# A change to a kernel

A Trainium2 kernel in Tile. Each change is traced through the code before it is run; then its result is given, and at the end why.

## The inputs

From the reference program:

~~~python
kernel_name = 'mk_adj_resnorm_d2_adj_64_d89787'
def setup_inputs(seed: int = 0):
    np.random.seed(seed)
    _w = jnp.asarray
    def _rec_inputs():
        import jax
        import jax.numpy as jnp
        _gk = jax.random.key(seed)
        x = -0.0002928 + 1 * jax.random.normal(jax.random.fold_in(_gk, 1), (8, 2048, 64), jnp.float32)
        _a = jax.random.bernoulli(jax.random.fold_in(_gk, 2), 0.00195312, (2048, 2048))
        _a = jnp.logical_or(_a, jnp.swapaxes(_a, -1, -2))
        _a = jnp.logical_or(_a, jnp.eye(2048, dtype=bool))
        _af = _a.astype(jnp.float32)
        _af = _af / jnp.maximum(_af.sum(-1, keepdims=True), 1.0)
        adj = _af
        return x, adj
    x, adj = _rec_inputs()
    def _L0_gnn_setup():
        import jax, jax.numpy as jnp
        import numpy as np
        key = jax.random.key(seed)
        ks = jax.random.split(key, 5)
        B, N, IN, OUT, K, D = (32, 2048, 64, 64, 3, 16)
        x = jax.random.normal(ks[0], (B, N, IN), dtype=jnp.float32)
        A = jax.random.uniform(ks[1], (N, N), dtype=jnp.float32)
        A = A / jnp.sum(A, axis=-1, keepdims=True)
        embedding = jax.random.normal(ks[2], (N, D), dtype=jnp.float32) * 0.3
        weight = jax.random.normal(ks[3], (D, K, IN, OUT), dtype=jnp.float32) * 0.1
        bias = jax.random.normal(ks[4], (D, OUT), dtype=jnp.float32) * 0.1
        return {'x': x, 'A': A, 'embedding': embedding, 'weight': weight, 'bias': bias}
    _L0_gnn_all = _L0_gnn_setup()
    _L0_gnn_in = {k: v for k, v in _L0_gnn_all.items() if k in ('embedding', 'weight', 'bias', )}
    del _L0_gnn_all
    def _L1_gnn_setup():
        import jax, jax.numpy as jnp
        import numpy as np
        B, N, IN_SIZE, K, OUT = (32, 2048, 64, 2, 64)
        NUM_MATRICES = 2 * K + 1
        key = jax.random.key(seed)
        k1, k2, k3, k4 = jax.random.split(key, 4)
        inputs_and_state = jax.random.normal(k1, (B, N, IN_SIZE), dtype=jnp.float32)
        support0 = jax.random.uniform(k2, (N, N), dtype=jnp.float32) / N
        support1 = jax.random.uniform(k3, (N, N), dtype=jnp.float32) / N
        fan_in, fan_out = (IN_SIZE * NUM_MATRICES, OUT)
        std = 1.414 * np.sqrt(2.0 / (fan_in + fan_out))
        weight = jax.random.normal(k4, (fan_in, fan_out), dtype=jnp.float32) * std
        bias = jnp.zeros((OUT,), dtype=jnp.float32)
        return {'inputs_and_state': inputs_and_state, 'support0': support0, 'support1': support1, 'weight': weight, 'bias': bias}
    _L1_gnn_all = _L1_gnn_setup()
    _L1_gnn_in = {k: v for k, v in _L1_gnn_all.items() if k in ('weight', 'bias', )}
    del _L1_gnn_all
    return {
        "x": x,
        "adj": adj,
        "L0_gnn_embedding": _L0_gnn_in["embedding"],
        "L0_gnn_weight": _L0_gnn_in["weight"],
        "L0_gnn_bias": _L0_gnn_in["bias"],
        "L1_gnn_weight": _L1_gnn_in["weight"],
        "L1_gnn_bias": _L1_gnn_in["bias"],
    }
~~~

## The kernel

This version passes the check below. Parts that the changes do not touch are left out, as marked.

~~~python
from contextlib import ExitStack
import concourse.bass as bass
import concourse.tile as tile
from concourse import mybir
from concourse.masks import make_identity
from concourse._compat import with_exitstack
F32 = mybir.dt.float32
F32R = mybir.dt.float32r
I32 = mybir.dt.int32
AF = mybir.ActivationFunctionType
ALU = mybir.AluOpType
AX = mybir.AxisListType
PSUM = bass.MemoryType.PSUM
P = 128
B, N, C = 8, 2048, 64
NT = N // P
D = 16
# ... lines 18 to 25 stand in the diff
    h, j = divmod(t, NT // 2)
    return adj[h, :, :, j * P : (j + 1) * P].rearrange("k m n -> m k n")
@with_exitstack
def pattern(
    ctx: ExitStack,
    tc: tile.TileContext,
    x: bass.AP,
    xT: bass.AP,
    adj: bass.AP,
    diag: bass.AP,
    rcols: bass.AP,
    bias: bass.AP,
    pack: bass.AP,
    w0: bass.AP,
    out: bass.AP,
    flag: bass.AP,
):
    nc = tc.nc
    def pool(stack, name, bufs, **kw):
        return stack.enter_context(tc.tile_pool(name=name, bufs=bufs, **kw))
    keep = pool(ctx, "fkeep", 1)
    work = pool(ctx, "fwork", 2)
# ... lines 48 to 56 stand in the diff
    work2 = pool(layer0, "fwork2", 2)
    def bank(name):
        return psum.tile([P, 2, 512], F32, tag="ps", name=name)
    z0 = [z0pool.tile([P, B * C], F32, tag=f"z0_{k}", name=f"z0_{k}") for k in range(NT)]
    z1 = keep.tile([P, NT, B * C], F32, tag="z1", name="z1")
    z2 = keep.tile([P, NT, B * C], F32, tag="z2", name="z2")
    z = [z0, [z1[:, t, :] for t in range(NT)], [z2[:, t, :] for t in range(NT)]]
    def bc(s, t):
# ... lines 65 to 75 stand in the diff
    ebias = const.tile([P, NT, C], F32, tag="ebias", name="ebias")
    w = [const.tile([P, D, C], F32, tag=f"w{k}", name=f"w{k}") for k in range(3)]
    v = const.tile([P, 3, C], F32, tag="v", name="v")
# ... lines 79 to 88 stand in the diff
        nc.vector.memset(idle, 0.0)
        for _ in range(WARM):
            nc.tensor.matmul(pb[0][:, 0, :], lhsT=idle[:, :P], rhs=idle[:, P:], start=True, stop=True)
        nc.vector.memset(eps, EPS)
        nc.vector.memset(part, 1.0 / C)
        make_identity(nc, ident)
        for j in range(4):
            for g in range(4):
                q = slice(32 * g, 32 * g + D)
                nc.tensor.matmul(
                    pb[g // 2][:, g % 2, j * C : (j + 1) * C], lhsT=eT[q, j * P : (j + 1) * P], rhs=b0_sb[q],
                    start=True, stop=True, tile_position=(32 * g, 0),
                )
        for h in range(2):
# ... lines 103 to 183 stand in the diff
                nc.tensor.transpose(pt[:, h, j * C : (j + 1) * C], src[q, 2 * j * C : 2 * (j + 1) * C], ident[q, q])
        tt = work2.tile([P, B // 2, P], F32, tag=tag, name=tag)
        nc.scalar.copy(
            tt.rearrange("p j (h n) -> p h j n", h=2), pt[:, :, : B // 2 * C].rearrange("p h (j n) -> p h j n", n=C)
        )
        return tt
    def wide(c):
        return c.unsqueeze(2).to_broadcast([P, B, C])
    def rsqrt(ss):
        def col(name):
            return work.tile(list(ss.shape), F32, tag=f"{name}{ss.shape[1]}", name=name)
        va = col("ln_v")
        nc.vector.scalar_tensor_tensor(va, ss, 1.0 / C, eps.to_broadcast(list(ss.shape)), ALU.mult, ALU.add)
        sd = col("ln_sd")
        nc.scalar.activation(sd, ss, AF.Sqrt, bias=eps, scale=1.0 / C)
        r0 = col("ln_r0")
        nc.vector.reciprocal(r0, sd)
        q = col("ln_q")
        nc.vector.scalar_tensor_tensor(q, r0, -0.5, r0, ALU.mult, ALU.mult)
        nc.vector.tensor_tensor(q, q, va, ALU.mult)
        r = col("ln_r")
        nc.vector.scalar_tensor_tensor(r, q, 1.5, r0, ALU.add, ALU.mult)
        return r
    def square_sums(src, to):
        sq = work.tile([P, B, C], F32, tag="ln_sq", name="sq")
        nc.scalar.activation(sq, src, AF.Square)
        nc.vector.tensor_reduce(to, sq, AX.X, ALU.add)
    def layernorm(src):
        s = work.tile([P, B], F32, tag="ln_s", name="s")
        nc.vector.tensor_reduce(s, src, AX.X, ALU.add)
        nc.vector.tensor_tensor(s, s, part, ALU.mult)
        xc = xcpool.tile([P, B, C], F32, tag="ln_xc", name="xc")
        nc.gpsimd.tensor_tensor(xc, src, wide(s), ALU.subtract)
        ss = work.tile([P, B], F32, tag="ln_ss", name="ss")
        square_sums(xc, ss)
        nc.gpsimd.tensor_tensor(xc, xc, wide(rsqrt(ss)), ALU.mult)
        return xc
    def store(t, r):
        got = xcpool.tile([P, B, C], F32, tag="ln_xc", name="got")
        nc.gpsimd.tensor_tensor(got, bc(2, t), wide(r), ALU.mult)
        nc.scalar.dma_start(out=out[t], in_=got)
    def mix0(t, tt, between):
        acc = work.tile([P, B, C], F32, tag="acc", name="acc")
        for g in range(2):
            part = acc[:, 4 * g : 4 * g + 4, :]
            nc.gpsimd.tensor_tensor(
                part.rearrange("p (j i) c -> p j i c", j=2),
                bc(0, t)[:, 4 * g : 4 * g + 4, :].rearrange("p (i j) c -> p j i c", j=2),
# ... lines 232 to 238 stand in the diff
                for i in range(2):
                    for k in range(3):
                        for j in range(2):
                            q = slice(j * C, (j + 1) * C)
                            nc.tensor.matmul(
                                pm[:, j, i], lhsT=tt[k][q, 2 * g + i, :], rhs=w[k][q, ds, :],
                                start=(k == 0), stop=(k == 2),
                            )
                for d in range(DG):
                    dd = dg * DG + d
                    nc.vector.scalar_tensor_tensor(
# ... lines 250 to 258 stand in the diff
                    nc.tensor.matmul(
                        pm[:, j, i * 3 * C : (i + 1) * 3 * C], lhsT=hT[q, 2 * g + i, :], rhs=v[q],
                        start=True, stop=True,
                    )
            got = pm[:, :, : 6 * C].rearrange("p j (i k c) -> p j i k c", i=2, k=3)
            bs = slice(4 * g, 4 * g + 4)
            for s in range(2):
                nc.scalar.copy(bc(s, t)[:, bs, :].rearrange("p (i j) c -> p j i c", j=2), got[:, :, :, 2 - s, :])
            nc.vector.tensor_tensor(
                bc(2, t)[:, bs, :].rearrange("p (i j) c -> p j i c", j=2), got[:, :, :, 0, :],
# ... lines 269 to 362 stand in the diff
            if t + 1 < NT:
                done["tt"] = operands(t + 1)
        new = t, mix0(t, tt, between)
        tt = done.get("tt")
# ... lines 367 to 375 stand in the diff
        return c
    def check():
        zeros = work.tile([P, NT], F32, tag="zeros", name="zeros")
        nc.vector.tensor_scalar(zeros, rcol, 0.0, None, ALU.is_equal)
        bad = work.tile([P, 1], F32, tag="bad", name="bad")
        nc.vector.tensor_tensor(bad, count("n_nz", nonzero), count("n_eq", equal), ALU.not_equal)
        nc.vector.tensor_add(bad, bad, count("n_0", zeros))
        ones = work.tile([P, 1], F32, tag="ones", name="ones")
        nc.vector.memset(ones, 1.0)
# ... lines 385 to 417 stand in the diff
            for i in range(8):
                k = 8 * c + i
                add_block([a], s[:, i, :], hls[k], k == 0, k == NT - 1)
# ... lines 421 to 427 stand in the diff
            if t == 11:
                late_values["scales"] = rsqrt(sums.rearrange("p t b -> p (t b)"))
# ... lines 430 to 442 stand in the diff
@with_exitstack
def general(
    ctx: ExitStack,
    tc: tile.TileContext,
    x: bass.AP,
    adj: bass.AP,
    bias: bass.AP,
    pack: bass.AP,
    w0: bass.AP,
    out: bass.AP,
):
    nc = tc.nc
    const = ctx.enter_context(tc.tile_pool(name="const", bufs=1))
    zpool = ctx.enter_context(tc.tile_pool(name="z", bufs=1))
    work = ctx.enter_context(tc.tile_pool(name="work", bufs=2))
    apool = ctx.enter_context(tc.tile_pool(name="adj", bufs=SLOTS))
    ps_hop = ctx.enter_context(tc.tile_pool(name="ps_hop", bufs=2, space=PSUM))
    ps_tp = ctx.enter_context(tc.tile_pool(name="ps_tp", bufs=2, space=PSUM))
    ps_mix = ctx.enter_context(tc.tile_pool(name="ps_mix", bufs=2, space=PSUM))
    z = [zpool.tile([P, 2, B, C], F32, tag=f"z{t}", name=f"z{t}") for t in range(NT)]
    ident = const.tile([P, P], F32, tag="ident", name="ident")
    make_identity(nc, ident)
    emb_sb = const.tile([P, NT, D], F32, tag="emb", name="emb_sb")
    ebias = const.tile([P, NT, C], F32, tag="ebias", name="ebias")
    w = [const.tile([P, D, C], F32, tag=f"w{k}", name=f"w{k}") for k in range(3)]
    v = const.tile([P, 3, C], F32, tag="v", name="v")
    bias1 = const.tile([P, C], F32, tag="bias1", name="bias1")
    def load_constants():
        nc.gpsimd.dma_start(out=emb_sb, in_=pack[:, : NT * D].rearrange("p (t d) -> p t d", d=D))
        b0_sb = work.tile([D, C], F32, tag="ln_xc", name="b0_sb")
        nc.gpsimd.dma_start(out=b0_sb, in_=bias[0:D, N // 4 :])
        for g in range(4):
            eT = work.tile([D, N // 4], F32, tag="acc", name=f"eT{g}")
            nc.gpsimd.dma_start(out=eT, in_=bias[32 * g : 32 * g + D, : N // 4])
# ... lines 477 to 482 left out
        wl = work.tile([P, 5, C], F32, tag="ln_sq", name="wl")
        nc.gpsimd.dma_start(
            out=wl, in_=pack[:, NT * D + C :].rearrange("p (k o) -> p k o", k=5)
        )
        w24 = work.tile([P, C], F32, tag="x2", name="w24")
        nc.vector.tensor_add(w24, wl[:, 2, :], wl[:, 4, :])
        nc.vector.tensor_sub(v[:, 0, :], wl[:, 0, :], w24)
        for h in range(2):
            q = slice(h * C, (h + 1) * C)
            nc.vector.tensor_add(v[q, 0, :], v[q, 0, :], ident[q, q])
        nc.vector.tensor_add(v[:, 1, :], wl[:, 1, :], wl[:, 3, :])
        nc.vector.tensor_scalar_mul(v[:, 2, :], w24, 2.0)
        nc.gpsimd.dma_start(out=bias1, in_=pack[:, NT * D : NT * D + C])
    blocks = {}
    def load_block(t, tag):
        a = apool.tile([P, NT, P], F32, tag="a", name=f"a{t}_{tag}")
        nc.sync.dma_start(out=a, in_=rows(adj, t))
# ... lines 500 to 505 left out
    def hop(t, src, ks):
        ph = ps_hop.tile([P, B, C], F32, tag="hop", name="ph")
        for j, k in enumerate(ks):
            nc.tensor.matmul(ph, lhsT=blocks[t][:, k, :], rhs=src(k), start=(j == 0), stop=(j == NT - 1))
        return ph
    def first_sums(slabs):
        accs = [ps_hop.tile([P, B, C], F32, tag="hop", name="ph") for _ in range(2)]
        accs += [ps_tp.tile([P, B, C], F32, tag="tp", name="pt") for _ in range(2)]
        for _ in range(2):
            pm = ps_mix.tile([P, 2, B, C], F32, tag="mix", name="pm")
            accs += [pm[:, 0], pm[:, 1]]
        for k in range(NT):
            for t in range(FIRST):
                nc.tensor.matmul(
                    accs[t], lhsT=slabs[k][:, t, :], rhs=z[k][:, 0], start=(k == 0), stop=(k == NT - 1)
                )
        for t in range(FIRST):
            nc.scalar.copy(z[t][:, 1], accs[t])
    def transpose(src, tag):
        tt = work.tile([P, B // 2, P], F32, tag=tag, name=tag)
        pt = ps_tp.tile([P, B // 2, P], F32, tag="tp", name="pt")
        for j in range(B // 2):
            nc.tensor.transpose(pt[:, j, :], src[:, 2 * j : 2 * j + 2, :], ident)
        nc.scalar.copy(tt, pt)
        return tt
    def layernorm(src):
        def col(name):
            return work.tile([P, B], F32, tag=name, name=name)
        def wide(c):
            return c.unsqueeze(2).to_broadcast([P, B, C])
        s = col("ln_s")
        nc.vector.tensor_reduce(s, src, AX.X, ALU.add)
        nm = col("ln_nm")
        nc.vector.tensor_scalar_mul(nm, s, -1.0 / C)
        xc = work.tile([P, B, C], F32, tag="ln_xc", name="xc")
        nc.gpsimd.tensor_tensor(xc, src, wide(nm), ALU.add)
        sq = work.tile([P, B, C], F32, tag="ln_sq", name="sq")
        nc.scalar.activation(sq, xc, AF.Square)
        ss = col("ln_ss")
        nc.vector.tensor_reduce(ss, sq, AX.X, ALU.add)
        va = col("ln_v")
        nc.vector.tensor_scalar(va, ss, 1.0 / C, EPS, ALU.mult, ALU.add)
# ... lines 548 to 554 left out
        nc.vector.tensor_scalar(q, q, -0.5, 1.5, ALU.mult, ALU.add)
        r = col("ln_r")
        nc.vector.tensor_mul(r, r0, q)
        nc.gpsimd.tensor_tensor(xc, xc, wide(r), ALU.mult)
        return xc
    def mix0(t, tt):
        acc = work.tile([P, B, C], F32, tag="acc", name="acc")
        for g in range(2):
            part = acc[:, 4 * g : 4 * g + 4, :]
            nc.gpsimd.tensor_tensor(
                part.rearrange("p (j i) c -> p j i c", j=2),
                z[t][:, 0, 4 * g : 4 * g + 4, :].rearrange("p (i j) c -> p j i c", j=2),
                ebias[:, t : t + 1, :].unsqueeze(1).to_broadcast([P, 2, 2, C]), ALU.add,
            )
            for dg in range(D // DG):
                ds = slice(dg * DG, (dg + 1) * DG)
                pm = ps_mix.tile([P, 2, 2, DG, C], F32, tag="mix", name="pm")
                for i in range(2):
                    for k in range(3):
                        for j in range(2):
                            q = slice(j * C, (j + 1) * C)
                            nc.tensor.matmul(
                                pm[:, j, i], lhsT=tt[k][q, 2 * g + i, :], rhs=w[k][q, ds, :],
# ... lines 578 to 585 left out
    def project(t, h, u):
        hT = transpose(h, "hT")
        for g in range(2):
            pm = ps_mix.tile([P, 2, 512], F32, tag="mix", name="pu")
            for i in range(2):
                for j in range(2):
                    q = slice(j * C, (j + 1) * C)
                    nc.tensor.matmul(
                        pm[:, j, i * 3 * C : (i + 1) * 3 * C], lhsT=hT[q, 2 * g + i, :], rhs=v[q],
                        start=True, stop=True,
                    )
            got = pm[:, :, : 6 * C].rearrange("p j (i k c) -> p j i k c", i=2, k=3)
            bs = slice(4 * g, 4 * g + 4)
            for k in range(2):
                nc.scalar.copy(u[t][:, k, bs, :].rearrange("p (i j) c -> p j i c", j=2), got[:, :, :, 2 - k, :])
            nc.vector.tensor_tensor(
                z[t][:, 0, bs, :].rearrange("p (i j) c -> p j i c", j=2), got[:, :, :, 0, :],
                bias1.unsqueeze(1).unsqueeze(1).to_broadcast([P, 2, 2, C]), ALU.add,
            )
    ks = list(range(NT))
    with tc.tile_pool(name="slab", bufs=1) as spool:
        slabs = []
        for k in range(NT):
            nc.scalar.dma_start(out=z[k][:, 0], in_=x[k])
            slabs.append(spool.tile([P, FIRST, P], F32, tag=f"s{k}", name=f"s{k}"))
# ... lines 611 to 623 left out
    ks = order
    order = next_order(order)
    behind = mixed = None
    for i, t in enumerate(order):
# ... lines 628 to 636 left out
        if behind is not None:
            mixed = bt, mix0(bt, tt)
# ... lines 639 to 643 left out
    ks = order
# ... lines 645 to 649 left out
    ks = order
    order = next_order(order)
    for i, t in enumerate(order):
        ph = hop(t, lambda k: z[k][:, 1], ks)
        acc = work.tile([P, B, C], F32, tag="acc", name="acc")
# ... lines 655 to 657 left out
def gnn_kernel(tc, x, xT, adj, diag, rcols, bias, pack, w0, out):
    nc = tc.nc
    with tc.tile_pool(name="flag", bufs=1) as fpool:
        flag = fpool.tile([1, 1], I32, tag="flag", name="flag")
        odd = pattern(tc, x, xT, adj, diag, rcols, bias, pack, w0, out, flag)
        with tc.If(odd > 0):
            general(tc, x, adj, bias, pack, w0, out)
def kernel(x, adj, L0_gnn_embedding, L0_gnn_weight, L0_gnn_bias, L1_gnn_weight, L1_gnn_bias):
# ... lines 666 to 670 left out
    def spread(a):
        to = _np.zeros((4, 32, a.shape[2]), a.dtype)
# ... lines 673 to 676 left out
    x, adj, emb = _np.asarray(x), _np.asarray(adj), _np.asarray(L0_gnn_embedding)
# ... lines 678 to 697 left out
    args = [nc.dram_tensor(k, a.shape, mybir.dt.from_np(a.dtype), kind="ExternalInput").ap() for k, a in arrays.items()]
    args.append(nc.dram_tensor("out_0", (NT, P, B, C), F32, kind="ExternalOutput").ap())
# ... lines 700 to 702 left out
    got = r.results[0]["out_0"]
    got = got.reshape(NT, P, 2, 2, 2, C).transpose(2, 4, 3, 0, 1, 5)
    return lay(got.reshape(B, N, C))
~~~

## The check

Each version is built for the chip and then run in the instruction-level simulator with its race detector on. The run must end, and the outputs must be finite and agree with the reference within bounds. A version can fail by a data race, a semaphore race, a deadlock, NaN or inf, wrong values, a read of memory that it has not written, or a refusal by the build. The simulator fills memory that was never written with NaN and refuses most reads of bytes that still belong to an earlier tile. Tile gives a tile its slot at its first write; tiles of one tag take their slots in the order in which the code first writes them, while other ready work may be reordered; a deadlock over slots is found when the kernel is built.

## Change 1, to the kernel above

~~~diff
--- before.py
+++ after.py
@@ -18,8 +18,8 @@
 DG = 4
 EPS = 1e-5
 FIRST = 8
-HL = 3
-RAW = 6
+HL = 7
+RAW = 5
 WARM = 7
 SLOTS = 3
 def rows(adj, t):
@@ -48,9 +48,11 @@
     xcpool = pool(ctx, "fxc", 4)
     rawp = pool(ctx, "fraw", RAW)
     spool = pool(ctx, "fs", 4)
+    rowpool = pool(ctx, "frow", 1, side="right")
+    scratch = pool(ctx, "fdram", 1, space=bass.MemoryType.DRAM)
     psum = pool(ctx, "fps", 4, space=PSUM)
     hops = ctx.enter_context(ExitStack())
-    hpool = pool(hops, "fhl", HL, side="right")
+    hpool = pool(ctx, "fhl", HL, side="right")
     z0pool = pool(hops, "fz0", 1, side="right")
     layer0 = ctx.enter_context(ExitStack())
     const = pool(layer0, "fconst", 1)
@@ -65,11 +67,11 @@
         return z[s][t].rearrange("p (b c) -> p b c", c=C)
     rcol = keep.tile([P, NT], F32, tag="rcol", name="rcol")
     equal = keep.tile([P, 2 * NT], F32, tag="equal", name="equal")
-    nonzero = keep.tile([P, 3 * NT], F32, tag="nonzero", name="nonzero")
+    nonzero = keep.tile([P, 2 * NT], F32, tag="nonzero", name="nonzero")
     eps = keep.tile([P, 1], F32, tag="eps", name="eps")
     part = keep.tile([P, B], F32, tag="part", name="part")
-    rrow = const.tile([P, N], F32, tag="rrow", name="rrow")
-    ident = const.tile([P, P], F32, tag="ident", name="ident")
+    rrow = rowpool.tile([P, N], F32, tag="rrow", name="rrow")
+    ident = keep.tile([P, P], F32, tag="ident", name="ident")
     pack_sb = const.tile([P, NT * D + C], F32, tag="pack", name="pack_sb")
     emb_sb = pack_sb[:, : NT * D].rearrange("p (t d) -> p t d", d=D)
     bias1 = pack_sb[:, NT * D :]
@@ -79,10 +81,15 @@
     def load(q, to, src):
         return tc.keep_in_program_order(q.dma_start(out=to, in_=src))
     late_copies = []
+    in_order = []
+    def ordered(ins):
+        if in_order:
+            tc.keep_in_program_order(ins)
     def first_constants():
         load(nc.scalar, z[0][0], x[0].rearrange("n b c -> n (b c)"))
         bias_sb = rawp.tile([P, N // 4 + C], F32, tag="raw", name="bias_sb")
         load(nc.scalar, bias_sb, bias)
+        load(nc.scalar, rcol, rcols)
         eT, b0_sb = bias_sb[:, : N // 4], bias_sb[:, N // 4 :]
         pb = [bank("pb") for _ in range(2)]
         idle = spool.tile([P, 5 * P], mybir.dt.bfloat16, tag="s", name="idle")
@@ -103,81 +110,81 @@
             to = ebias[:, 8 * h : 8 * h + 8, :].rearrange("p (g t) c -> p g (t c)", g=2)
             late_copies.append((to, pb[h][:, :, : 4 * C]))
     wl = work2.tile([P, 5, C], F32, tag="t0", name="wl")
-    loads = [(rcol, rcols), (pack_sb, pack[:, : NT * D + C])]
-    loads += [(wl.rearrange("p k o -> p (k o)"), pack[:, NT * D + C :]), (rrow, diag.to_broadcast([P, N]))]
+    loads = [(pack_sb, pack[:, : NT * D + C]), (wl.rearrange("p k o -> p (k o)"), pack[:, NT * D + C :])]
     loads += [(w[k].rearrange("p d o -> p (d o)"), w0[k]) for k in range(3)]
+    loads += [(rrow, diag.to_broadcast([P, N]))]
     def work_out_weights():
-        nc.vector.tensor_sub(w[0], w[0], w[2])
-        nc.vector.tensor_scalar_mul(w[2], w[2], 2.0)
+        ordered(nc.vector.tensor_sub(w[0], w[0], w[2]))
+        ordered(nc.vector.tensor_scalar_mul(w[2], w[2], 2.0))
         w24 = work2.tile([P, C], F32, tag="w24", name="w24")
-        nc.vector.tensor_add(w24, wl[:, 2, :], wl[:, 4, :])
-        nc.vector.tensor_sub(v[:, 0, :], wl[:, 0, :], w24)
+        ordered(nc.vector.tensor_add(w24, wl[:, 2, :], wl[:, 4, :]))
+        ordered(nc.vector.tensor_sub(v[:, 0, :], wl[:, 0, :], w24))
         for h in range(2):
             q = slice(h * C, (h + 1) * C)
-            nc.vector.tensor_add(v[q, 0, :], v[q, 0, :], ident[q, q])
-        nc.vector.tensor_add(v[:, 1, :], wl[:, 1, :], wl[:, 3, :])
-        nc.vector.tensor_scalar_mul(v[:, 2, :], w24, 2.0)
+            ordered(nc.vector.tensor_add(v[q, 0, :], v[q, 0, :], ident[q, q]))
+        ordered(nc.vector.tensor_add(v[:, 1, :], wl[:, 1, :], wl[:, 3, :]))
+        ordered(nc.vector.tensor_scalar_mul(v[:, 2, :], w24, 2.0))
         mean = work2.tile([P, 4], F32, tag="mean", name="mean")
-        nc.vector.tensor_reduce(mean[:, :3], v, AX.X, ALU.add)
-        nc.vector.tensor_reduce(mean[:, 3:], bias1, AX.X, ALU.add)
-        nc.vector.tensor_scalar_mul(mean, mean, 1.0 / C)
-        nc.vector.tensor_tensor(v, v, mean[:, :3].unsqueeze(2).to_broadcast([P, 3, C]), ALU.subtract)
-        nc.vector.tensor_tensor(bias1, bias1, mean[:, 3:].to_broadcast([P, C]), ALU.subtract)
-    in_order = []
-    def vector(ins):
-        if in_order:
-            tc.keep_in_program_order(ins)
-    def load_slab(k, n0, width):
-        raw = rawp.tile([P, width], F32, tag="raw", name="raw")
+        ordered(nc.vector.tensor_reduce(mean[:, :3], v, AX.X, ALU.add))
+        ordered(nc.vector.tensor_reduce(mean[:, 3:], bias1, AX.X, ALU.add))
+        ordered(nc.vector.tensor_scalar_mul(mean, mean, 1.0 / C))
+        ordered(nc.vector.tensor_tensor(v, v, mean[:, :3].unsqueeze(2).to_broadcast([P, 3, C]), ALU.subtract))
+        ordered(nc.vector.tensor_tensor(bias1, bias1, mean[:, 3:].to_broadcast([P, C]), ALU.subtract))
+    def load_slab(src, shape):
+        raw = rawp.tile(shape, F32, tag="raw", name="raw")
+        load(nc.sync, raw, src)
+        return raw
+    def slab(k, n0, width):
         h, j = divmod(n0, N // 2)
-        tc.keep_in_program_order(nc.sync.dma_start(out=raw, in_=adj[h, k, :, j : j + width]))
-        return raw
+        return load_slab(adj[h, k, :, j : j + width], [P, width])
     def places(raw):
         s = spool.tile(list(raw.shape), F32R, tag="s", name="s")
-        vector(nc.vector.tensor_scalar(s, raw, 0.0, None, ALU.not_equal))
+        ordered(nc.vector.tensor_scalar(s, raw, 0.0, None, ALU.not_equal))
         return s
-    def places_equal(raw, n0, count):
-        s = spool.tile(list(raw.shape), F32R, tag="s", name="s")
-        nc.vector.scalar_tensor_tensor(
-            s, raw, 0.0, rrow[:, n0 : n0 + raw.shape[1]], ALU.add, ALU.is_equal, accum_out=count
+    def test(k, h):
+        raw = slab(k, h * HALF, HALF)
+        r, count = rrow[:, h * HALF : (h + 1) * HALF], equal[:, h * NT + k : h * NT + k + 1]
+        return lambda: ordered(
+            nc.vector.scalar_tensor_tensor(raw, raw, 0.0, r, ALU.add, ALU.is_equal, accum_out=count)
         )
-        return s
-    def places_counted(raw, count):
-        s = spool.tile(list(raw.shape), F32R, tag="s", name="s")
-        nc.vector.tensor_scalar(s, raw, 0.0, 0.0, ALU.not_equal, ALU.add, accum_out=count)
-        return s
-    def halves(src, pool=hpool, tag="hl"):
-        hl = pool.tile([P, 2, B * C], F32R, tag=tag, name="hl")
-        nc.scalar.copy(hl[:, 0], src)
-        vector(nc.vector.tensor_tensor(hl[:, 1], src, hl[:, 0], ALU.subtract))
-        return hl
+    def halves(src, to):
+        ordered(nc.scalar.copy(to[0], src))
+        ordered(nc.vector.tensor_tensor(to[1], src, to[0], ALU.subtract))
+        return to
     def add_block(accs, s, hl, first, last):
         for i, a in enumerate(accs):
             for h in range(2):
                 nc.tensor.matmul(
-                    a, lhsT=s[:, i * P : (i + 1) * P], rhs=hl[:, h],
+                    a, lhsT=s[:, i * P : (i + 1) * P], rhs=hl[h],
                     start=(first and h == 0), stop=(last and h == 1),
                 )
-    def run(steps, ahead=2):
-        got = {}
-        for i in range(-ahead, len(steps)):
-            if i + ahead < len(steps):
-                got[i + ahead] = steps[i + ahead][0]()
+    todo = []
+    def run(steps, ahead=2, far=4):
+        features, got = {}, {}
+        for i in range(-far, len(steps)):
+            if i + far < len(steps):
+                features[i + far] = steps[i + far][0]()
+            if 0 <= i + ahead < len(steps):
+                got[i + ahead] = steps[i + ahead][1]()
             if i >= 0:
-                steps[i][1](*got.pop(i))
+                steps[i][2](got.pop(i), features.pop(i))
+                for _ in range(2):
+                    if todo:
+                        todo.pop(0)()
                 yield
     def banks(n):
         pairs = [bank("acc") for _ in range(n // 2)]
         return [p[:, i] for p in pairs for i in range(2)]
-    def evict(s, t, a, on_act):
+    def evict(to, t, a, on_act):
+        r = rcol[:, t : t + 1]
         if on_act:
-            got = work.tile([P, B * C], F32, tag="acc", name="got")
-            nc.scalar.activation(got, a, AF.Copy, scale=rcol[:, t : t + 1])
-            nc.gpsimd.tensor_tensor(z[s][t], z[s][t], got, ALU.add)
+            got = work.tile(list(a.shape), F32, tag="acc", name="got")
+            ordered(nc.scalar.activation(got, a, AF.Copy, scale=r))
+            ordered(nc.gpsimd.tensor_tensor(to, to, got, ALU.add))
         else:
-            nc.vector.scalar_tensor_tensor(z[s][t], a, rcol[:, t : t + 1], z[s][t], ALU.mult, ALU.add)
-    def transpose(src, tag):
-        pt = bank("pt")
+            ordered(nc.vector.scalar_tensor_tensor(to, a, r, to, ALU.mult, ALU.add))
+    def transpose(src, tag, pt=None):
+        pt = bank("pt") if pt is None else pt
         for j in range(B // 2):
             for h in range(2):
                 q = slice(h * C, (h + 1) * C)
@@ -232,7 +239,7 @@
                 ebias[:, t : t + 1, :].unsqueeze(1).to_broadcast([P, 2, 2, C]), ALU.add,
             )
             for dg in range(D // DG):
-                if g == 1 and dg == 2:
+                if g == 1 and dg == D // DG - 1:
                     between()
                 ds = slice(dg * DG, (dg + 1) * DG)
                 pm = bank("pm").rearrange("p j (i d c) -> p j i d c", i=2, d=DG)
@@ -250,9 +257,9 @@
                         part, pm[:, :, :, d, :].rearrange("p j i c -> p (j i) c"), emb_sb[:, t, dd : dd + 1], part, ALU.mult, ALU.add
                     )
         return layernorm(acc)
-    def project(t, hT):
+    def project(t, hT, pus=None):
         for g in range(2):
-            pm = bank("pu")
+            pm = bank("pu") if pus is None else pus[g]
             for i in range(2):
                 for j in range(2):
                     q = slice(j * C, (j + 1) * C)
@@ -269,94 +276,198 @@
                 bias1.unsqueeze(1).unsqueeze(1).to_broadcast([P, 2, 2, C]), ALU.add,
             )
     HALF = N // 2
+    Q = N // 4
+    BC = B * C // 2
+    KK = NT // 2
     first_constants()
-    def hop_x(g, k):
+    sums_of = scratch.tile([KK, 2, P, 4, Q], F32, tag="sums", name="sums_of")
+    S1, S2, S4, S3 = range(4)
+    couple = []
+    def put_together(g, kk):
+        x0, x1 = couple
+        couple.clear()
+        to = z2[:, 4 * (kk % 4) : 4 * (kk % 4) + 4, :]
+        for i, (a, b, op) in enumerate((
+            (x0[:, 1], x1[:, 1], ALU.add), (to[:, S1], x0[:, 0], ALU.subtract),
+            (x1[:, 0], to[:, S2], ALU.subtract), (x0[:, 0], x0[:, 1], ALU.subtract),
+        )):
+            ordered(nc.vector.tensor_tensor(to[:, i], a, b, op))
+        ordered(nc.gpsimd.dma_start(out=sums_of[kk, g], in_=to))
+    def hop_x(g, kk, j):
+        k = kk + KK * j
+        def features():
+            if g == 0 and k > 0:
+                load(nc.sync, z[0][k], x[k].rearrange("n b c -> n (b c)"))
         def operands():
+            hl = [hpool.tile([P, B * C], F32R, tag="hl", name="hl") for _ in range(2)]
             if g == 0 and k == 0:
-                raws = [load_slab(0, j * HALF // 2, HALF // 2) for j in range(2)]
-                hl = halves(z[0][0])
-                in_order.append(True)
-                ss = [places(raw) for raw in raws]
+                s = spool.tile([P, 2, Q], F32R, tag="s", name="s")
+                raws = [load_slab(adj[h, 0, :, :Q], [P, Q]) for h in range(2)]
+                halves(z[0][0], hl)
+                for h in range(2):
+                    ordered(nc.vector.tensor_scalar(s[:, h], raws[h], 0.0, None, ALU.not_equal))
                 for to, src in late_copies:
-                    vector(nc.vector.tensor_copy(to, src))
-                in_order.clear()
-                return ss, hl
-            if g == 0:
-                load(nc.sync, z[0][k], x[k].rearrange("n b c -> n (b c)"))
-            raw = load_slab(k, g * HALF, HALF)
-            if (g or k >= 8) and loads:
-                load(nc.sync, *loads.pop(0))
-            return [places(raw)], halves(z[0][k])
-        def use(ss, hl):
-            if k == 0:
+                    ordered(nc.vector.tensor_copy(to, src))
+                return s, hl
+            raw = load_slab(adj[:, k, :, g * Q : (g + 1) * Q].rearrange("h m n -> m h n"), [P, 2, Q])
+            return places(raw), halves(z[0][k], hl)
+        def use(got, _):
+            s, hl = got
+            if kk == 0 and j == 0:
                 accs[:] = banks(8)
-            n = 8 // len(ss)
-            for j, s in enumerate(ss):
-                add_block(accs[n * j : n * (j + 1)], s, hl, k == 0, k == NT - 1)
-            if k == NT - 1:
+            last = kk == KK - 1 and j == 1
+            add_block(accs, s.rearrange("p h n -> p (h n)"), hl, kk == 0 and j == 0, last)
+            if last:
                 for i, a in enumerate(accs):
-                    t = 8 * g + i
+                    t = 4 * g + i if i < 4 else 4 * g + i + 4
                     if i % 2:
-                        nc.vector.tensor_scalar_mul(z[1][t], a, rcol[:, t : t + 1])
+                        ordered(nc.vector.tensor_scalar_mul(z[1][t], a, rcol[:, t : t + 1]))
                     else:
-                        nc.scalar.activation(z[1][t], a, AF.Copy, scale=rcol[:, t : t + 1])
-                if g == 1:
+                        ordered(nc.scalar.activation(z[1][t], a, AF.Copy, scale=rcol[:, t : t + 1]))
+            seen = work.tile([P, 2, Q], mybir.dt.bfloat16, tag="ln_sq", name="seen")
+            i = g * NT + k
+            ordered(nc.scalar.activation(seen, s, AF.Copy, accum_out=nonzero[:, i : i + 1]))
+            couple.append(s)
+            if j == 1:
+                put_together(g, kk)
+        return features, operands, use
+    M1, M6, M7, M5, M3, M2, M4 = PRODUCTS = (
+        ((0, 0), "B11", None), (S2, "T2", None), (S3, "T3", None), (S1, "T1", (1, 1)),
+        (S4, "B22", (0, 1)), ((0, 1), "B21", (0, 0)), ((1, 1), "T4", (1, 0)),
+    )
+    def seven_products(s, to, done, first=None):
+        sums, kept = [], {}
+        def sum_of_y(kk, name):
+            def quarter(half, b):
+                return z[s][kk + KK * (half - 1)][:, (b - 1) * BC : b * BC]
+            def add(to, a, b, op):
+                ordered(nc.vector.tensor_tensor(to, a, b, op))
+                return to
+            if name[0] == "B":
+                return quarter(int(name[1]), int(name[2]))
+            if name == "T2":
+                if kk % 2 == 0:
+                    tag = "acc" if kk < KK // 2 else "ln_sq"
+                    kept[kk // 2] = work.tile([P, 2, BC], F32, tag=tag, name="t2")
+                y = kept[kk // 2][:, kk % 2]
+                return add(y, add(y, quarter(2, 2), quarter(1, 2), ALU.subtract), quarter(1, 1), ALU.add)
+            y = xcpool.tile([P, BC], F32, tag="ln_xc", name="y")
+            if name == "T4":
+                return add(y, kept[kk // 2][:, kk % 2], quarter(2, 1), ALU.subtract)
+            a, b = (quarter(1, 2), quarter(1, 1)) if name == "T1" else (quarter(2, 2), quarter(1, 2))
+            return add(y, a, b, ALU.subtract)
+        def step(p, kk):
+            which, name, finished = PRODUCTS[p]
+            def features():
+                if first is not None and (p, kk) == (1, 2):
+                    first(*sums[1])
+                hl = hpool.tile([P, 2, BC], F32R, tag="hl", name="hl")
+                return halves(sum_of_y(kk, name), [hl[:, 0], hl[:, 1]])
+            def operands():
+                if isinstance(which, tuple):
+                    S = places(slab(kk + KK * which[1], which[0] * HALF, HALF))
+                else:
+                    S = spool.tile([P, 2, Q], F32, tag="s", name="s")
+                    load(nc.sync, S, sums_of[kk, :, :, which, :].rearrange("g m n -> m g n"))
+                    S = S.rearrange("p g n -> p (g n)").bitcast(F32R)
+                if s == 1 and loads:
+                    load(nc.sync, *loads.pop(0))
+                return S
+            def use(S, hl):
+                if p == 0 and kk == 0:
+                    sums.extend([bank("accT") for _ in range(2)] for _ in range(2))
+                acc = sums[p % 2]
+                for i in range(2):
+                    for h in range(2):
+                        for c in range(2):
+                            nc.tensor.matmul(
+                                acc[i][:, c], lhsT=hl[h][:, i * P : (i + 1) * P], rhs=S[:, c * 512 : (c + 1) * 512],
+                                start=(kk == 0 and h == 0), stop=(kk == KK - 1 and h == 1),
+                            )
+                if kk < KK - 1:
+                    return
+                for i in range(2):
+                    for c in range(2):
+                        todo.append(lambda i=i, c=c: put(acc[i][:, c], i, c))
+                while p == 6 and todo:
+                    todo.pop(0)()
+                if finished is not None:
+                    todo.extend([lambda: None, lambda: None])
+                    done(*finished, acc)
+                if s == 1 and p == 4:
                     work_out_weights()
-        return operands, use
-    def hop_z1(g, k):
-        def operands():
-            i = g * NT + k
-            return places_equal(load_slab(k, g * HALF, HALF), g * HALF, equal[:, i : i + 1]), halves(z[1][k])
-        def use(s, hl):
-            if k == 0:
-                accs[:] = [bank("accT") for _ in range(B // 2)]
-            for i in range(B // 2):
-                for h in range(2):
-                    for c in range(2):
-                        nc.tensor.matmul(
-                            accs[i][:, c], lhsT=hl[:, h, i * P : (i + 1) * P], rhs=s[:, c * 512 : (c + 1) * 512],
-                            start=(k == 0 and h == 0), stop=(k == NT - 1 and h == 1),
-                        )
-            if k == NT - 1:
-                for i in range(B // 2):
-                    for c in range(2):
-                        n0, t0 = g * HALF + c * 512, 8 * g + 4 * c
-                        to = z2[:, t0 : t0 + 4, i * P : (i + 1) * P]
-                        r = rrow[:, n0 : n0 + 512].rearrange("p (t n) -> p t n", n=P)
-                        got = accs[i][:, c].rearrange("p (t n) -> p t n", n=P)
-                        if c == 0:
-                            nc.vector.tensor_tensor(to, got, r, ALU.mult)
-                        else:
-                            nc.scalar.copy(to, got)
-                            nc.gpsimd.tensor_tensor(to, to, r, ALU.mult)
-        return operands, use
+            def put(src, i, c):
+                src = src.rearrange("p (t n) -> p t n", n=P)
+                def add(where, first, op=ALU.add):
+                    ordered(nc.vector.tensor_tensor(to(*where, i, c), to(*first, i, c), src, op))
+                product = PRODUCTS[p]
+                if product is M1:
+                    ordered(nc.scalar.copy(to(0, 0, i, c), src))
+                elif product is M6:
+                    add((0, 1), (0, 0))
+                elif product is M7:
+                    add((1, 0), (0, 1))
+                elif product is M5:
+                    add((1, 1), (1, 0))
+                    add((0, 1), (0, 1))
+                else:
+                    add(finished, finished, ALU.subtract if product is M4 else ALU.add)
+            return features, operands, use
+        return [step(p, kk) for p in range(7) for kk in range(KK)]
+    def to_z2(a, b, i, c):
+        return z2[:, 8 * a + 4 * c : 8 * a + 4 * c + 4, (2 * b + i) * P : (2 * b + i + 1) * P]
+    def times_r(a, b, i, c):
+        n0 = a * HALF + c * 512
+        r = rrow[:, n0 : n0 + 512].rearrange("p (t n) -> p t n", n=P)
+        ordered(nc.gpsimd.tensor_tensor(to_z2(a, b, i, c), to_z2(a, b, i, c), r, ALU.mult))
+    def done_z2(a, b, acc):
+        for c in range(2):
+            for i in range(2):
+                todo.append(lambda i=i, c=c: times_r(a, b, i, c))
     accs = []
-    for _ in run([hop(g, k) for hop in (hop_x, hop_z1) for g in range(2) for k in range(NT)]):
+    in_order.append(True)
+    steps = [hop_x(g, kk, j) for g in range(2) for kk in range(KK) for j in range(2)]
+    for _ in run(steps + seven_products(1, to_z2, done_z2)):
         pass
+    while todo:
+        todo.pop(0)()
+    in_order.clear()
+    for _ in range(2):
+        bank("skip")
     def operands(t):
         xt = work2.tile([P, B // 2, P], F32, tag="t0", name="xt")
         nc.gpsimd.dma_start(out=xt, in_=xT[t])
         return [xt, transpose(z[1][t], "t1"), z[2][t].rearrange("p (j n) -> p j n", n=P)]
-    def hop_h(g, first, n, k):
-        def operands():
-            if g == 0 and k == NT - 1:
-                project(mixed[0], transpose(mixed[1].rearrange("p b c -> p (b c)"), "hT"))
-                layer0.close()
-            i = g * NT + k
-            return places_counted(load_slab(k, first * P, n * P), nonzero[:, i : i + 1]), halves(z[0][k])
-        def use(s, hl):
-            if k == 0:
-                accs[:] = banks(n)
-            add_block(accs, s, hl, k == 0, k == NT - 1)
-            if k == NT - 1:
-                for i, a in enumerate(accs):
-                    evict(1, first + i, a, i % 2)
-        return operands, use
-    third = run([hop_h(g, first, n, k) for g, (first, n) in enumerate(((0, 4), (8, 8), (4, 4))) for k in range(NT)])
+    zT, tpool = {}, ExitStack()
+    def first_of_h(x0, x1):
+        project(mixed[0], transpose(mixed[1].rearrange("p b c -> p (b c)"), "hT", x0), (x1, x0))
+        layer0.close()
+        in_order.append(True)
+        t_pool = pool(tpool, "fzT", 1, reuse_waits="tile")
+        for a in range(2):
+            for c in range(2):
+                zT[a, c] = t_pool.tile([P, 4, B * C], F32, tag=f"zT{a}{c}", name="zT")
+    def to_zT(a, b, i, c):
+        return zT[a, c][:, :, (2 * b + i) * P : (2 * b + i + 1) * P]
+    def done_zT(a, b, acc):
+        def back(i, c):
+            bank = acc[i][:, c].rearrange("p (u n) -> p u n", u=2)
+            for u in range(2):
+                t = 4 * i + 2 * c + u
+                for j in range(2):
+                    src = zT[a, t // 4][:, t % 4, (2 * b + j) * P : (2 * b + j + 1) * P]
+                    nc.tensor.transpose(bank[:, u, j * P : (j + 1) * P], src, ident)
+            for u in range(2):
+                t = 8 * a + 4 * i + 2 * c + u
+                evict(z[1][t][:, b * BC : (b + 1) * BC], t, bank[:, u], c)
+        for i in range(2):
+            for c in range(2):
+                todo.append(lambda i=i, c=c: back(i, c))
     mixed = None
     tt = operands(0)
     for t in range(NT):
         done = {}
+        test(t // 2, t % 2)()
         def between():
             if mixed is not None:
                 done["hT"] = transpose(mixed[1].rearrange("p b c -> p (b c)"), "hT")
@@ -367,9 +478,6 @@
         if mixed is not None:
             project(mixed[0], done["hT"])
         mixed = new
-    for _ in third:
-        pass
-    hops.close()
     def count(name, src):
         c = work.tile([P, 1], F32, tag=name, name=name)
         nc.vector.tensor_reduce(c, src, AX.X, ALU.add)
@@ -385,33 +493,68 @@
         pf = bank("pf")
         nc.tensor.matmul(pf[0:1, 0, 0:1], lhsT=bad, rhs=ones, start=True, stop=True)
         nc.vector.tensor_scalar(flag, pf[0:1, 0, 0:1], 0.0, None, ALU.is_gt)
+    def load_flag():
         loaded, (odd,) = nc.values_load_multi_w_load_instructions(flag[0:1, 0:1], min_val=0, max_val=1)
         for load in loaded:
             behind.enter_context(tc.issue_after(load.ins))
         return odd
-    late = pool(ctx, "flate", 1, reuse_waits="tile")
-    ks = [0, 1, 2, 3, 8, 9, 10, 11, 12, 13, 14, 15, 4, 5, 6, 7]
+    EARLY = 8
+    late = []
+    ks = list(range(NT))
     hls = {}
     sums = keep.tile([P, 8, B], F32, tag="sums", name="sums")
     late_values = {}
     def hop_g(k):
+        tests = []
+        def features():
+            if k == 0:
+                hops.close()
+            if k == EARLY:
+                tpool.close()
+            if k in (0, EARLY):
+                side = dict(side="right") if k == 0 else {}
+                late.append(pool(ctx, f"flate{k}", 1, reuse_waits="tile", **side))
+            hl = late[-1].tile([P, 2, B * C], F32R, tag=f"hl{k}", name="hl")
+            hls[k] = halves(z[1][k], [hl[:, 0], hl[:, 1]])
+            return hls[k]
         def operands():
-            hls[k] = halves(z[1][k], late, f"hl{k}")
-            return places(load_slab(k, 0, HALF)), hls[k]
+            s = places(slab(k, 0, HALF))
+            if k > 0:
+                tests.append(test(KK + (k - 1) // 2, (k - 1) % 2))
+            if k == NT - 1:
+                tests.append(test(NT - 1, 1))
+            return s
         def use(s, hl):
-            if k == ks[0]:
-                accs[:] = banks(8)
-            add_block(accs, s, hl, k == ks[0], k == ks[-1])
-            if k == ks[-1]:
+            if k == 0:
+                bank("skip"), bank("skip")
+                accs[:] = banks(4)
+                add_block(accs, s, hl, True, False)
+                waiting.append((s[:, 4 * P :], hl, True, False))
+                return
+            add_block(accs[:4], s, hl, False, k == NT - 1)
+            if k == 1:
+                while todo:
+                    todo.pop(0)()
+                accs.extend(banks(4))
+                add_block(accs[4:], *waiting.pop())
+            add_block(accs[4:], s[:, 4 * P :], hl, False, k == NT - 1)
+            todo.extend(tests)
+            if k == NT - 1:
                 for t, a in enumerate(accs):
-                    evict(2, t, a, t % 2)
-        return operands, use
+                    evict(z[2][t], t, a, t % 2)
+                while todo:
+                    todo.pop(0)()
+        return features, operands, use
+    waiting = []
     def hop_tile(t, c):
         def operands():
+            in_order.clear()
             raw = rawp.tile([P, 8, P], F32, tag="raw", name="raw")
             tc.keep_in_program_order(nc.sync.dma_start(out=raw, in_=rows(adj, t)[:, 8 * c : 8 * c + 8, :]))
-            return (places(raw),)
-        def use(s):
+            return places(raw)
+        def features():
+            pass
+        def use(s, _):
             if c == 0:
                 late_values["acc"] = bank("a")[:, 0]
             a = late_values["acc"]
@@ -421,7 +564,9 @@
             if c == 0:
                 return
             if t == 9:
-                late_values["odd"] = check()
+                check()
+            if t == 10:
+                late_values["odd"] = load_flag()
             for o in (2 * t - 16, 2 * t - 15):
                 if o < 8:
                     square_sums(bc(2, o), sums[:, o, :])
@@ -430,13 +575,14 @@
             if t >= 12:
                 for o in (2 * t - 24, 2 * t - 23):
                     store(o, late_values["scales"][:, o * B : (o + 1) * B])
-            evict(2, t, a, False)
+            evict(z[2][t], t, a, False)
             ss = work.tile([P, B], F32, tag="ln_ss", name="ss")
             square_sums(bc(2, t), ss)
             store(t, rsqrt(ss))
-        return operands, use
+        return features, operands, use
     behind = ExitStack()
-    for _ in run([hop_g(k) for k in ks] + [hop_tile(t, c) for t in range(8, NT) for c in range(2)]):
+    third = seven_products(0, to_zT, done_zT, first_of_h)
+    for _ in run(third + [hop_g(k) for k in ks] + [hop_tile(t, c) for t in range(8, NT) for c in range(2)]):
         pass
     behind.close()
     return late_values["odd"]
~~~

### Trace

1. Hunks in order.
 - `HL` 3 to 7, `RAW` 6 to 5.
 - New pools `frow` (right side) and `fdram` (DRAM). `hpool` moves from `hops` to `ctx`.
 - `nonzero` shrinks to 2*NT columns. `rrow` moves to `rowpool`, `ident` to `keep`.
 - `ordered` replaces `vector`. `rcol` loads early, and `loads` is re-ordered.
 - `halves` writes into given views. `run` gains a third stage and a `todo` list.
 - `mix0` calls `between` at the last `dg`. `project` and `transpose` accept given banks.
 - `hop_x` loads quarter slabs and stores sums through `sums_of`. `hop_z1` and `hop_h` become `seven_products`, a Strassen-Winograd scheme.
 - The tail gets `features`, two `flate` pools, `test` for the equality counts, and `load_flag`.

2. Algebra of the products. The output is S^T·y, with S quarter (k-half, n-half). `which` is (column half, row half): `slab(kk + KK*which[1], which[0]*HALF, HALF)`. So with A = S^T, A11=(0,0), A12=(0,1), A21=(1,0), A22=(1,1). Winograd needs S1=A21+A22, S2=S1-A11, S3=A11-A21, S4=A12-S2. In `put_together`, x0 is the slab of rows kk and x1 that of rows kk+8; index 1 is the column half. x0[:,1]=A21, x1[:,1]=A22, x0[:,0]=A11, x1[:,0]=A12. S1=x0[1]+x1[1], S2=S1-x0[0], S4=x1[0]-S2, S3=x0[0]-x0[1]. `S1, S2, S4, S3 = range(4)` makes S4 index 2 and S3 index 3, matching the order written. Correct.

3. Feature sums. T1=B12-B11, T2=B22-T1=B22-B12+B11, T3=B22-B12, T4=T2-B21. The code gives T2=(q(2,2)-q(1,2))+q(1,1), T1=q(1,2)-q(1,1), T3=q(2,2)-q(1,2) and T4=T2-q(2,1). All agree. Products: M1=A11B11, M6=S2T2, M7=S3T3, M5=S1T1, M3=S4B22, M2=A12B21, M4=A22T4. Results: C11=M1+M2, C12=M1+M6+M5+M3, C21=M1+M6+M7-M4, C22=M1+M6+M7+M5. In `put`, M1 goes to (0,0), (0,1)=C(0,0)+M6, (1,0)=(0,1)+M7, (1,1)=(1,0)+M5, then (0,1)+=M5. M3 finishes (0,1), M2 (0,0), and M4 subtracts into (1,0). The listed order is M1, M6, M7, M5, M3, M2, M4. Correct.

4. Does `PRODUCTS[p]` unpack consistently? The chained assignment binds M1, M6, M7, M5, M3, M2, M4 and `PRODUCTS` to one tuple, so `product is M1` holds by identity. Could equal tuples confuse it? All differ.

5. Rounding. The sums of 0/1 places run over small integers (S1 0..2, S2 -1..2, S4 -2..2), exact in F32R. `to` is z2's F32 storage, the DRAM tile is F32, and the reload into an F32 tile is bitcast to F32R. A builder rule that wants producers of F32R matmul operands rounded could object; the producer is a DMA. The Trainium skill says a float32r source is read as float32 and a float32r destination always casts and needs GpSimd, so the F32 tile with a bitcast avoids that cast on `nc.sync`. No printed line shows such a rule firing.

6. z2 as staging. `put_together` uses `z2[:, 4*(kk%4) : +4, :]`, shape [P,4,512], matching [P,2,Q]=[P,2,512] slices? `x0[:,1]` is [P,Q] with Q=512 (N//4=512). The tile `s` is [P,2,512] and `to[:,i]` is [P,512]. B*C=512. Correct. The DMA `sums_of[kk,g]` is [P,4,Q], also matching. Reuse of a z2 slice four kk later waits on the store through Tile's tracking. The M1 copy into z2 comes later and is also tracked.

7. DRAM read after write. `sums_of[kk,:,:,which,:]` is [2,P,Q], rearranged to [P,2,Q]. It is a pool tile in DRAM space, so accesses are tracked; slabs for g=0 and g=1 precede product M6. Columns: S gets `p (g n)`, so position g*512+n is half-column g*Q+n. The slab halves hold `adj[:,k,:,gQ:(g+1)Q]`, whose h index is the column half. Consistent with `slab`.

8. hop_x. Eight accumulators: s flattened `(h n)` gives eight 128-blocks; i<4 is column tile 4g+i, i≥4 is 8+4g+(i-4)=4g+i+4. Correct. Start at kk=0,j=0 and stop at kk=7,j=1. At k==0, g==0, places are loaded as two [P,Q] raws.
 - Does the g=0 loop load z0 in order? `features` loads x[k] at far=4, and `operands` halves it at ahead=2. z0[0] comes from `first_constants`.
 - hl ring: 7 slots, two per step. Live steps i..i+2 need 6. Allocation for i+2 needs the slots of steps i-1 or earlier; 7 slots cover three full steps plus one. Fine.
 - spool has 4. `couple` holds x0 until j=1's use. At iteration i, s for i+2 is written, while live are i-1 (when j=1), i and i+1: four. The readers of i-2 have been issued. Fine.

9. `run` at the change from `hop_x` to products: features of M1 kk=0 run four steps early. `sum_of_y(0,"B11")` reads z[1][0], but z[1] is written in `use` of the last step of each g. Steps: 32 in hop_x, indices 0..31; the product's step 32 features run at i=28. z1 tiles 0..3 and 8..11 come out at step 15 (g=0), and tiles 4..7, 12..15 at step 31. M1 kk=0..3 at i=28..31 read z1 tiles 0..3, written at step 15. At i=31 features of step 35 (kk=3) precede use of step 31; tile 3 is good. kk=4 runs at i=32, after step 31. Correct. Its hl: features held four ahead, tag "hl" with shape [P,2,256], 7 slots.
 - Do slots deadlock in the mix? At i=28 a product hl (step 32) is first written before hop_x hl of step 30. Order: step 30's two are written at i=28 after step 32's. Ring after step 29's pair: 32, 30a, 30b, 33, 31a, 31b, 34, 35. At i=29, 31b needs slot 7 back: 29's, with use at i=29. Sequence ...28a,28b,29a,29b,32,30a,30b: 30b takes the slot of 27b. At i=29: 33 takes 28a (used at i=28), 31a takes 28b, 31b takes 29a, whose use is issued at i=29 later than this write.

10. That needs care: 31b's write waits on step 29's matmuls, issued later in program order. Recounted: between 29a and 31b stand 29b, 32, 30a, 30b, 33, 31a, 31b, which is seven after 29a, so 31b reuses 29a's slot. The write of 31b is `ordered` on the vector queue. Step 29's matmuls need s of step 29 and hl 29, written at i=27, and the accumulators. They wait on nothing later than 31b, so PE can run them. Slot release depends on accessors traced; `hl` tiles are first written by `ordered` scalar and vector instructions kept in program order. The scheduler places 31b only after 29's matmuls, which are not themselves ordered behind it. So it closes.
 - At i=30: 34 takes 29b (used at 29). At i=31: 35 takes 32's slot?

11. Continued: after 31b come 34 (29b's slot), then at i=31, 35 takes 32's slot. Count from 32: 30a, 30b, 33, 31a, 31b, 34, 35 is seven after 32. Step 32's matmuls come at i=32 and need `bank("accT")` after hop_x's eviction at step 31, which is `ordered`, after 35's `halves`, also `ordered`. Under round-robin slots 35 waits for step 32's matmul, which waits for banks freed by evictions placed behind 35's halves: a cycle. But slots come from a free pool, not a rotation: by i=31, step 30's 30a and 30b are free once step 30's matmuls ran. Live then are 32, 33, 34, 31a, 31b: five, leaving two. Likewise at i=29, live 32, 33, 29a, 29b, 30a, 30b is six; 31a fills the seventh and 31b waits on 29's matmuls only. So the free-pool reading of Tile closes it.

12. PSUM. Four two-bank slots fill all eight banks. `sums` are four accT pairs, held for all seven products through alternation p%2. `put` of p is spread at two per step, finishing before p+2 starts; `done` adds two pauses and four more items: ten items, five steps of eight. In `third`, `done_zT`'s `back` writes transposes into acc[i][:,c] after `put` read it, before p+2's start. Good. `ident` is now in `keep`.
 - `first(*sums[1])` fires at features of (1,2): step 10, i=6, before p=1's first use at i=8. sums[1] is free then. `mixed` is read at call time: the closure uses `mixed` of the last tile, since `third` starts only after the loop. The tail mixing loop runs before it.

13. `skip` banks: `bank("skip")` never written takes no slot. Tile gives slots at first write, so these are inert. In `hop_g` k=0, two accs pairs wait for p=5's banks (drained), and the other two extend after `todo` empties at k=1. `waiting` keeps s of k=0 for one step: spool 4, live k=0..3; fine.

14. `test` overwrites raw in place with `ordered`, counts over columns `h*NT+k`: `t//2, t%2` covers k 0..7, `hop_g` covers (8..15): k=1..15 gives fifteen, plus (15,1). All 32 columns are written. `nonzero` 32 columns come from `seen`. In `hop_g` tests wait in `tests` after the operands step and reach `todo` only in `use`; in the raw ring of 5, at i, the slab of i+2 and the tests of i, i+1 and i+2 are live. Tests pop two per step, one added, so no backlog grows. `rrow` loads through `loads` before its first use at p=4.

15. Pools. `tpool`'s `fzT` opens after `layer0.close()` with `reuse_waits`; `hops` (z0) closes at k=0 features, whose z0 readers ended with mix0. `late[0]` on the right holds eight hl of 4 KiB each, 32 KiB, the size z0's sixteen 2 KiB tiles leave. `fzT` takes 4×8 KiB = 32 KiB against the freed constants; `flate8` reuses its place after `tpool.close()` at k=8 features, which runs at hop_g index 4, when p=6's `back` items for `todo` remain.
 - Last product p=6 ends at index -1; its four `back` items queue with two pauses, popped two per step: gone by index 2, or by k=1. But z[1][k] read by features k=8 is at index 4; k<4 features run before. M4 finishes (1,0), z1 tiles 8..15, columns half 0, and M2's (0,0), tiles 0..7, drained long before. Consistent.

16. Forecast. The scheme's algebra, indices and slot turnover agree on each trip traced. The riskiest access is the features stage reading z1 tiles four steps ahead of the M4 eviction, closed by k=8 coming at index 4 after `todo` empties at k=1. Remaining doubt is slot turnover under `ordered` and the bitcast F32R operand. A pass is the likelier outcome.

Verdict before the run: it passes the check (chance of passing: 70 in 100).

### Result

The version deadlocked.

~~~text
DeadlockException: Deadlock detected!
Tile got_5867 (needed by I-5868, InstActivation from kernel.py::182) is waiting for a slot of tag 'acc' of pool 'fwork' (bufs=2); all of that tag's slots are held by t2_5346, t2_5414.
Tile raw_6026 (needed by I-6027, InstDMACopy from kernel.py::82) is waiting for a slot of tag 'raw' (without tag= or offset=, a tile's tag is its name) of pool 'fraw' (bufs=5); all of that tag's slots are held by raw_5931, raw_5946, raw_5963, raw_5980, raw_5995.
If the tiles on a line above must be live at the same time, raise bufs= for their tag or give some of them another tag.
  line 846, in kernel: with tile.TileContext(nc) as tc:
~~~

## Trying a fix

Line one of the message: got_5867, written by the ScalarE branch of `evict`, waits for tag `acc` of `fwork` (2 slots), both held by t2_5346 and t2_5414. `sum_of_y` puts the T2 tiles for kk 0 and 2 there in M6 and reads them again for T4 of M4. But `back(0, 1)` of M5 evicts with `c` = 1 during M3, kk = 2. The ScalarE work for M4 is ordered behind that write, so no slot returns. Line two follows: raw_6026 is a later slab, and the five raws wait for `places` ordered on VectorE behind the stall. The change's `kept` tiles set it off. A repair must give `got` slots that no tile holds across products. `xcpool`'s `ln_xc` has four, used by the short-lived `y`.

~~~diff
--- before.py
+++ after.py
@@ -179,5 +179,5 @@
         r = rcol[:, t : t + 1]
         if on_act:
-            got = work.tile(list(a.shape), F32, tag="acc", name="got")
+            got = xcpool.tile(list(a.shape), F32, tag="ln_xc", name="got")
             ordered(nc.scalar.activation(got, a, AF.Copy, scale=r))
             ordered(nc.gpsimd.tensor_tensor(to, to, got, ALU.add))
~~~

T2 keeps `acc` and `ln_sq` alone until T4. Each `got` in `ln_xc` is freed by the next GpSimd add, and each `y` by its `halves`, so neither outlasts its own step. A tile of at most 2 KiB fits the existing slot, and no space is added. The tail evictions share the four slots with `store`, in code order. The remaining risk is a fault hidden behind this deadlock: the bitcast operand, the late pools or the raw ring near the end. Chance of passing: 77 in 100.

The patched version passed the check.

The run confirms the cause: with `got` in `ln_xc` the build ends and the check passes; the patched version was not run on a chip. The patch cures the fault and keeps the whole change. It gives up only some room in `ln_xc`, now shared with `y`, `layernorm` and `store`. The try's step from "The ScalarE work for M4" to the held slots lacks a link: the last reads of T2 are VectorE subtractions in `sum_of_y`. They stand behind the VectorE subtraction of an earlier `halves`, which reads a ScalarE copy ordered behind the write of `got`. "A repair must give `got` slots" is too strong: a VectorE eviction in `back` needs no `got`.

## Why change 1 failed

A slot comes free only after its holder's last access, and `ordered` keeps an engine's later work behind a write that waits for one. If every slot's holder has its last reader behind that write, on the same engine or through a value that the engine still owes, no slot can come free. Before the change the printed users of `acc` were `mix0`'s sum and `evict`'s `got`. Neither waited for a later user of the tag, so two slots were enough.

On a chip. The build stops while the instructions are being ordered, so no program exists and nothing reaches a chip.

The trace in hindsight. No step visited `evict`. Step 1 omits its hunk, and step 12 follows `back` only as far as "writes transposes into acc[i][:,c]", never to the line after them, `evict(z[1][t][:, b * BC : (b + 1) * BC], t, bank[:, u], c)`. 

Step 3 checked T2 and T4 as algebra and did not ask how long `kept` lives or which tag it occupies. Steps 8 to 14 counted the `hl`, `s`, PSUM and `raw` rings, while `fwork`, with two slots per tag, was never counted. Listing every allocation that can take the tag `acc`, the computed `tag=tag` included, would have shown the two long-lived tiles and a request between their first write and last read.

The run with `s == 1` is free of this, because `times_r` allocates no tile, while `back` reaches `evict`. Step 16's claim that slot turnover agreed covers only the trips traced, and the `acc` tag of `fwork` was not among them. The free-pool reading in step 11 fits both results: the first build got past the point where that step feared a cycle, and the patched version passed with the `hl` ring unchanged.

Step 15 is wrong that the readers of `z0` ended with `mix0`: `sum_of_y` reads `z[0]` in the products with `s == 0`. Those reads still come before `hops.close()` in the code, so this did not cause the failure. Its first part also says that `back` items remain at index 4, while its second part rightly has them gone by k = 1.

To carry over. When a change keeps tiles alive over several phases under an existing tag, list every other allocation of that tag, including those in deferred callbacks, and look for one that comes, in program order, between the tiles' first write and their last read. It is safe if a spare slot remains, or if the last access of some holder does not itself wait, through an engine's order, its operands, another slot or anything else, for the new tile's write.
